# Row-index setup on the Pool engine, PSUM placement of the conditioning select tree and its mask, the buffer for the last fused step, and the schedule of the weight-rounding pieces

A Trainium2 kernel in raw Bass, reviewed for correctness before it was run.

## The reference

~~~python
import numpy as np
import jax
import jax.numpy as jnp
def _softmax(x, axis=-1):
    return jax.nn.softmax(x, axis=axis)
def _gelu(x):
    return jax.nn.gelu(x, approximate=True)
def _silu(x):
    return jax.nn.silu(x)
def _sigmoid(x):
    return jax.nn.sigmoid(x)
def _layernorm(x, axis=-1, eps=1e-05):
    m = jnp.mean(x, axis=axis, keepdims=True)
    v = jnp.var(x, axis=axis, keepdims=True)
    return (x - m) / jnp.sqrt(v + eps)
def _scatter_add(tgt, idx, src, axis=0):
    return tgt.at[idx].add(src)
def _segment_sum(src, seg, n):
    return jax.ops.segment_sum(src, seg, n)
kernel_name = 'mk_adaln_ffn_d1_seqx_r8_cbd707'
def setup_inputs(seed: int=0):
    np.random.seed(seed)
    _w = jnp.asarray
    def _rec_inputs():
        import jax
        import jax.numpy as jnp
        _rk = jax.random.key(seed)
        x = -0.000125 + 0.9999 * jax.random.normal(jax.random.fold_in(_rk, 1), (32, 32, 256), jnp.float32)
        _lenS = 32 - jax.random.randint(jax.random.fold_in(_rk, 7), (32,), 0, max(1, 32 // 4) + 1, jnp.int32)
        _lenS2 = 32 - jax.random.randint(jax.random.fold_in(_rk, 8), (32,), 0, max(1, 32 // 4) + 1, jnp.int32)
        itok_B_0_7 = jax.random.randint(jax.random.fold_in(_rk, 11), (32,), 0, 8, jnp.int32)
        fside_8xS_0 = -0.00162727 + 0.0609077 * jax.random.normal(jax.random.fold_in(_rk, 12), (8, 32), jnp.float32)
        return (x, itok_B_0_7, fside_8xS_0)
    x, itok_B_0_7, fside_8xS_0 = _rec_inputs()
    def _L0_cond_setup():
        import jax, jax.numpy as jnp
        import numpy as np
        B, C, T = (64, 32, 256)
        D, N = (32, 8)
        key = jax.random.key(seed)
        k_x, k_s, k_w, k_b = jax.random.split(key, 4)
        scale = 1.0 / np.sqrt(C)
        x = jax.random.normal(k_x, (B, C, T), dtype=jnp.float32)
        subjects = jax.random.randint(k_s, (B,), 0, N, dtype=jnp.int64)
        weights = jax.random.normal(k_w, (N, C, D), dtype=jnp.float32) * scale
        bias = jax.random.normal(k_b, (N, D), dtype=jnp.float32) * scale
        return {'x': x, 'subjects': subjects, 'weights': weights, 'bias': bias}
    _L0_cond_all = _L0_cond_setup()
    _L0_cond_in = {k: v for k, v in _L0_cond_all.items() if k in ('weights',)}
    del _L0_cond_all
    def _L0_ffn_setup():
        import jax, jax.numpy as jnp
        import numpy as np
        B, S, H, I = (1, 64, 256, 768)
        def _quantized_matmul(x, w, scale):
            wq = w.astype(jnp.float8_e4m3fn).astype(x.dtype)
            y = jnp.einsum('bsi,io->bso', x, wq)
            return y * scale
        key = jax.random.key(seed)
        ks = jax.random.split(key, 7)
        return {'x': jax.random.normal(ks[0], (B, S, H), dtype=jnp.float32), 'gate_w': jax.random.normal(ks[1], (H, I), dtype=jnp.float32) * 0.02, 'up_w': jax.random.normal(ks[2], (H, I), dtype=jnp.float32) * 0.02, 'down_w': jax.random.normal(ks[3], (I, H), dtype=jnp.float32) * 0.02, 'gate_scale': jax.random.uniform(ks[4], (I,), dtype=jnp.float32, minval=0.5, maxval=1.5), 'up_scale': jax.random.uniform(ks[5], (I,), dtype=jnp.float32, minval=0.5, maxval=1.5), 'down_scale': jax.random.uniform(ks[6], (H,), dtype=jnp.float32, minval=0.5, maxval=1.5)}
    _L0_ffn_all = _L0_ffn_setup()
    _L0_ffn_in = {k: v for k, v in _L0_ffn_all.items() if k in ('gate_w', 'up_w', 'down_w', 'gate_scale', 'up_scale', 'down_scale')}
    del _L0_ffn_all
    return {'x': x, 'itok_B_0_7': itok_B_0_7, 'fside_8xS_0': fside_8xS_0, 'L0_cond_weights': _L0_cond_in['weights'], 'L0_ffn_gate_w': _L0_ffn_in['gate_w'], 'L0_ffn_up_w': _L0_ffn_in['up_w'], 'L0_ffn_down_w': _L0_ffn_in['down_w'], 'L0_ffn_gate_scale': _L0_ffn_in['gate_scale'], 'L0_ffn_up_scale': _L0_ffn_in['up_scale'], 'L0_ffn_down_scale': _L0_ffn_in['down_scale']}
def reference(x, itok_B_0_7, fside_8xS_0, L0_cond_weights, L0_ffn_gate_w, L0_ffn_up_w, L0_ffn_down_w, L0_ffn_gate_scale, L0_ffn_up_scale, L0_ffn_down_scale):
    import jax
    import jax.numpy as jnp
    def _L0_cond_ref(x, subjects, weights, bias):
        import jax, jax.numpy as jnp
        import numpy as np
        B, C, T = (64, 32, 256)
        D, N = (32, 8)
        w = weights[subjects]
        b = bias[subjects]
        out = jnp.einsum('bct,bcd->bdt', x, w)
        out = out + b[:, :, None]
        return out
    def _L0_ffn_ref(x, gate_w, up_w, down_w, gate_scale, up_scale, down_scale):
        import jax, jax.numpy as jnp
        import numpy as np
        B, S, H, I = (1, 64, 256, 768)
        def _quantized_matmul(x, w, scale):
            wq = w.astype(jnp.float8_e4m3fn).astype(x.dtype)
            y = jnp.einsum('bsi,io->bso', x, wq)
            return y * scale
        gate = jax.nn.silu(_quantized_matmul(x, gate_w, gate_scale))
        up = _quantized_matmul(x, up_w, up_scale)
        fuse = gate * up
        return _quantized_matmul(fuse, down_w, down_scale)
    x = x + _L0_ffn_ref(_L0_cond_ref(x, itok_B_0_7, L0_cond_weights, fside_8xS_0), L0_ffn_gate_w, L0_ffn_up_w, L0_ffn_down_w, L0_ffn_gate_scale, L0_ffn_up_scale, L0_ffn_down_scale)
    return x
_drawn_inputs = setup_inputs
def setup_inputs(seed=0):
    import zlib
    import numpy as np
    out = dict(_drawn_inputs(seed))
    spreads = {}
    factors = {'fside_8xS_0': 8.0,
     'L0_ffn_gate_scale': 5.005,
     'L0_ffn_up_scale': 5.915,
     'L0_ffn_down_scale': 5.704}
    for name, (base, spread) in spreads.items():
        noise = np.random.default_rng([zlib.crc32(name.encode()), seed]).standard_normal(out[name].shape)
        drawn = base * np.exp(spread * noise) if base else spread * noise
        out[name] = jnp.asarray(drawn.astype(out[name].dtype))
    for name, factor in factors.items():
        out[name] = (out[name] * factor).astype(out[name].dtype)
    return out
~~~

## The kernel before

This version failed with a data race:

~~~text
RaceCondition: Serialization hazard (Pool instruction with Q7 core 0 writing SBUF partitions 32-47 then Pool instruction with Q7 core 2 writing SBUF partitions 32-47): the earlier instruction is Pool instruction #7 and engine Pool is only synchronized with Pool instructions through #4 when the current instruction issues; two Q7 cores both reading, or both writing, the same 16 SBUF partitions at the same time can corrupt data and hang the Pool engine (seen on trn2 hardware). Make the Pool engine wait for the earlier instruction's completion before it issues the current one.
Earlier instruction:
I-187 :  PL Iota out=[dt.float32@iota_p_set+32:[[1, 32], [1, 1]]] pattern=[[0, 1]] base=0 channel_multiplier=1  update:S[iota_made]++1
Current instruction:
I-191 :  PL TensorCopy wait:S[const_ld]>=16 out=[dt.float32r@bias_r_set:[[32, 128], [1, 32]]] in=[dt.float32@const_in_set+256:[[300, 128], [1, 32]]]  update:S[bias_hi_made]++1
~~~

~~~python
from contextlib import ExitStack
import concourse.bass as bass
from concourse import mybir
ALU = mybir.AluOpType
ACT = mybir.ActivationFunctionType
BF16 = mybir.dt.bfloat16
F32 = mybir.dt.float32
F32R = mybir.dt.float32r
I32 = mybir.dt.int32
U32 = mybir.dt.uint32
P = 128
def adaln_ffn(
    nc: bass.Bass,
    x: bass.AP,
    subjects: bass.AP,
    consts: bass.AP,
    weights: bass.AP,
    down_scale: bass.AP,
    out: bass.AP,
):
    B, C, T = out.shape
    D = C
    N = 8
    J = P // C
    G = B // J
    KC = T // P
    IC = weights.shape[0]
    HALVES = 2
    TOK = B * D // HALVES
    GH = G // HALVES
    GU = 2 * KC * P
    WCOL = GU + T
    STEPS = IC * HALVES
    LAG = 2
    SLOTS = 4
    BITS = 3
    PAIRS = N // 2
    LAST = 2
    LO_ROW = 32
    WARM = (8, 2, 1, 1)
    STEP = [(i, n) for i in range(IC - 3) for n in range(HALVES)] + [(i, n) for n in range(HALVES)
                                                                     for i in range(IC - 3, IC)]
    HALF_DONE = [max(s for s, (_, m) in enumerate(STEP) if m == n) for n in range(HALVES)]
    assert TOK == 512 and B * C == G * P and weights.shape[2] == WCOL
    EXPONENT = 0x7F800000
    LEAST = 2.0 ** -6
    BELOW = 1.0 - 2.0 ** -15
    SHIFT = 2.0 ** (23 - 3)
    BIAS = N * D
    SCALES = BIAS + D
    CONSTS = SCALES + 2 * IC
    FLAT = G
    out_rows = out.rearrange("(g j) c t -> (j c) g t", j=J)
    with ExitStack() as ctx:
        def sb(name, shape, dt=F32):
            return ctx.enter_context(nc.sbuf_tensor(name, shape, dt))
        def ps(name, shape):
            return ctx.enter_context(nc.psum_tensor(name, shape, F32))
        def sem(name):
            return ctx.enter_context(nc.semaphore(name))
        x_sb = sb("x_sb", [P, G, T])
        subj_i = sb("subj_i", [P, G + B], I32)
        const_in = sb("const_in", [P, CONSTS])
        cond_rep = const_in[:, 0:BIAS].rearrange("p (q e d) -> p q e d", e=2, d=D)
        bias_in = const_in[:, BIAS:BIAS + D]
        scale_col = const_in[:, SCALES:CONSTS]
        down_sc = sb("down_sc", [P, T])
        w_in = sb("w_in", [P, IC, WCOL])
        w_big = sb("w_big", [P, IC, WCOL])
        w_q = sb("w_q", [P, IC, WCOL], F32R)
        bit_of = sb("bit_of", [P, BITS], I32)
        iota_p = sb("iota_p", [P, 1])
        big_least = sb("big_least", [P, 1])
        warm = sb("warm", [P, P], BF16)
        ones_f = sb("ones_f", [P, P])
        ones_r = sb("ones_r", [P, P], F32R)
        pick_b = sb("pick_b", [P, B])
        cond_bd = sb("cond_bd", [P, G, P])
        bits_sb = sb("bits_sb", [P, BITS - 1, G], I32)
        bias_r = sb("bias_r", [P, D], F32R)
        bias_tok = sb("bias_tok", [P, B, D], F32R)
        h_hi = sb("h_hi", [P, HALVES, KC, TOK], F32R)
        h_lo = sb("h_lo", [P, HALVES, KC, TOK], F32R)
        silu = sb("silu", [P, 2, TOK])
        f_hi = sb("f_hi", [P, SLOTS, TOK], F32R)
        f_lo = sb("f_lo", [P, SLOTS, TOK], F32R)
        y_sc = sb("y_sc", [P, G, T])
        res = sb("res", [P, G, T])
        acc = ps("acc", [P, 4, 512])
        gu = ps("gu", [P, 2, 2, 512])
        warm_ps = gu[:, 0, 0]
        tree = [gu[:, 0, 1].rearrange("p (q g d) -> p q g d", g=GH, d=D),
                gu[:, 1, 0].rearrange("p (q g d) -> p q g d", g=GH, d=D)]
        bits = [gu[:, 1, 1, 0:G].bitcast(I32), bits_sb[:, 0], bits_sb[:, 1]]
        subj_in = sem("subj_in")
        const_ld = sem("const_ld")
        down_sc_ld = sem("down_sc_ld")
        x_ld = [sem(f"x_ld{n}") for n in range(HALVES)]
        w_ld = [sem(f"w_ld{i}") for i in range(IC)]
        warm_set = sem("warm_set")
        iota_made = sem("iota_made")
        ones_set = sem("ones_set")
        least_set = sem("least_set")
        bit_set = sem("bit_set")
        bd_zeroed = sem("bd_zeroed")
        bits_made = sem("bits_made")
        bias_pick_made = sem("bias_pick_made")
        tree_even = [sem(f"tree_even{n}") for n in range(HALVES)]
        tree_level = [sem(f"tree_level{n}") for n in range(HALVES)]
        cond_placed = [sem(f"cond_placed{n}") for n in range(HALVES)]
        bias_hi_made = sem("bias_hi_made")
        bias_lo_made = sem("bias_lo_made")
        bias_placed = sem("bias_placed")
        ones_made = sem("ones_made")
        h_made = sem("h_made")
        h_hi_made = sem("h_hi_made")
        h_lo_made = sem("h_lo_made")
        quant_power = sem("quant_power")
        quant_big = sem("quant_big")
        sum_dve = sem("sum_dve")
        sum_pool = sem("sum_pool")
        quant_dve = sem("quant_dve")
        quant_pool = sem("quant_pool")
        gate_made = sem("gate_made")
        up_made = sem("up_made")
        silu_made = sem("silu_made")
        fuse_made = sem("fuse_made")
        f_hi_made = sem("f_hi_made")
        f_lo_made = sem("f_lo_made")
        down_made = sem("down_made")
        y_made = sem("y_made")
        y_scaled = sem("y_scaled")
        res_dve = sem("res_dve")
        res_pool = sem("res_pool")
        stored = sem("stored")
        block = ctx.enter_context(nc.Block())
        GATE = KC * P
        BIGS = ((0, 0, GU), (1, 0, WCOL), (0, GU, WCOL)) + tuple((i, 0, WCOL) for i in range(2, IC))
        DVE_PIECES = ((0, 0, GATE), (0, GU, WCOL), (2, 0, WCOL), (1, GU, WCOL))
        POOL_PIECES = ((0, GATE, GU), (1, 0, GU)) + tuple((i, 0, WCOL) for i in range(3, IC))
        def big_count(i, lo):
            return 1 + [b for b, (t, l, h) in enumerate(BIGS) if t == i and l <= lo < h][0]
        def wait_quant(eng, i, lo):
            for pieces, done in ((DVE_PIECES, quant_dve), (POOL_PIECES, quant_pool)):
                for e, (t, l, h) in enumerate(pieces):
                    if t == i and l <= lo < h:
                        eng.wait_ge(done, e + 1)
        @block.sync
        def _(sp):
            def load_x(n):
                sp.dma_start(x_sb[:, n * GH:(n + 1) * GH], x[n]).then_inc(x_ld[n], 16)
            def load_w(i):
                sp.dma_start(w_in[:, i], weights[i]).then_inc(w_ld[i], 16)
            sp.dma_start(const_in[:], consts).then_inc(const_ld, 16)
            load_x(0)
            load_w(1)
            load_x(1)
            for i in range(2, IC):
                load_w(i)
            sp.dma_start(down_sc[:], down_scale.partition_broadcast(P)).then_inc(down_sc_ld, 16)
            for m0, m1, pool_tiles, dve_tiles in ((0, 2, 1, 1), (2, 4, 2, 2), (4, 5, 3, 2), (5, 7, 4, 3), (7, 8, 4, 4)):
                sp.wait_ge(res_pool, pool_tiles)
                sp.wait_ge(res_dve, dve_tiles)
                sp.dma_start(out_rows[:, m0:m1], res[:, m0:m1]).then_inc(stored, 16)
            sp.wait_ge(stored, 16 * 5)
        @block.scalar
        def _(act):
            act.dma_start(subj_i[:], subjects).then_inc(subj_in, 16)
            act.dma_start(w_in[:, 0], weights[0]).then_inc(w_ld[0], 16)
            def big(b):
                i, lo, hi = BIGS[b]
                act.wait_ge(quant_power, 1 + max(i, 0 if b == 0 else 1))
                nc.scalar.activation(w_big[:, i, lo:hi], w_big[:, i, lo:hi], ACT.Relu, bias=big_least[:],
                                     scale=BELOW * SHIFT).then_inc(quant_big, 1)
            nc.scalar.preload_act_table(ACT.Silu)
            act.wait_ge(const_ld, 16)
            nc.scalar.copy(tree[0][:, 2:PAIRS], cond_rep[:, 2:PAIRS, 0].unsqueeze(2).to_broadcast([P, 2, GH, D])
                           ).then_inc(tree_even[0], 1)
            nc.scalar.copy(tree[1], cond_rep[:, :, 0].unsqueeze(2).to_broadcast([P, PAIRS, GH, D])
                           ).then_inc(tree_even[1], 1)
            def place(n):
                groups = slice(n * GH, (n + 1) * GH)
                act.wait_ge(tree_level[n], BITS)
                for j in range(0, 2):
                    rows = slice(j * C, (j + 1) * C)
                    nc.scalar.copy(cond_bd[rows, groups, j * D:(j + 1) * D],
                                   tree[n][rows, 0]).then_inc(cond_placed[n], 1)
            def high_of_h(n, k):
                act.wait_ge(h_made, KC * n + k + 1)
                nc.scalar.copy(h_hi[:, n, k], acc[:, KC * n + k]).then_inc(h_hi_made, 1)
            act.wait_ge(bd_zeroed, 1)
            act.wait_ge(least_set, 1)
            place(0)
            big(0)
            high_of_h(0, 0)
            big(1)
            place(1)
            high_of_h(0, 1)
            big(2)
            high_of_h(1, 0)
            high_of_h(1, 1)
            def silu_of(s):
                act.wait_ge(gate_made, s + 1)
                if s >= 2:
                    act.wait_ge(fuse_made, s - 1)
                i = STEP[s][0]
                nc.scalar.activation(silu[:, s % 2], gu[:, s % 2, 0], ACT.Silu,
                                     scale=scale_col[:, i:i + 1]).then_inc(silu_made, 1)
            def round_of(s, cols, count):
                act.wait_ge(fuse_made, count)
                if s >= SLOTS:
                    act.wait_ge(down_made, s - SLOTS + 1)
                nc.scalar.copy(f_hi[:, s % SLOTS, cols], gu[:, s % 2, 1, cols]).then_inc(f_hi_made, 1)
            for s in range(STEPS):
                silu_of(s)
                if s < IC - 2:
                    big(s + 3)
                if s < STEPS - 1:
                    round_of(s, slice(0, TOK), s + 1)
            for q in range(LAST):
                round_of(STEPS - 1, slice(q * TOK // LAST, (q + 1) * TOK // LAST), STEPS + q)
        @block.gpsimd
        def _(pool):
            for r in range(0, P, LO_ROW):
                nc.gpsimd.iota(iota_p[r:r + LO_ROW], [[0, 1]], base=0, channel_multiplier=1,
                               allow_small_or_imprecise_dtypes=True).then_inc(iota_made, 1)
            pool.wait_ge(const_ld, 16)
            nc.gpsimd.tensor_copy(bias_r[:], bias_in).then_inc(bias_hi_made, 1)
            pool.wait_ge(bias_hi_made, 1)
            nc.gpsimd.tensor_tensor(bias_r[LO_ROW:2 * LO_ROW], bias_in[LO_ROW:2 * LO_ROW],
                                    bias_r[LO_ROW:2 * LO_ROW].bitcast(F32), ALU.subtract).then_inc(bias_lo_made, 1)
            pool.wait_ge(bias_pick_made, 1)
            pool.wait_ge(bias_lo_made, 1)
            for n in range(HALVES):
                batches = slice(n * TOK // D, (n + 1) * TOK // D)
                shape = [P, TOK // D, D]
                nc.gpsimd.tensor_tensor(bias_tok[:, batches], pick_b[:, batches].unsqueeze(2).to_broadcast(shape),
                                        bias_r[:].bitcast(F32).unsqueeze(1).to_broadcast(shape),
                                        ALU.mult).then_inc(bias_placed, 1)
            for e, (i, lo, hi) in enumerate(POOL_PIECES):
                pool.wait_ge(quant_big, big_count(i, lo))
                nc.gpsimd.tensor_tensor(w_in[:, i, lo:hi], w_in[:, i, lo:hi], w_big[:, i, lo:hi],
                                        ALU.add).then_inc(sum_pool, 1)
                pool.wait_ge(sum_pool, e + 1)
                nc.gpsimd.tensor_tensor(w_q[:, i, lo:hi], w_in[:, i, lo:hi], w_big[:, i, lo:hi],
                                        ALU.subtract).then_inc(quant_pool, 1)
            for m, scaled in ((1, 1), (2, 2), (4, 3), (5, 4)):
                pool.wait_ge(x_ld[m // GH], 16)
                pool.wait_ge(y_scaled, scaled)
                nc.gpsimd.tensor_tensor(res[:, m], y_sc[:, m], x_sb[:, m], ALU.add).then_inc(res_pool, 1)
        @block.vector
        def _(dve):
            def power(i, lo=0, hi=WCOL):
                dve.wait_ge(w_ld[i], 16)
                nc.vector.tensor_scalar(w_big[:, i, lo:hi].bitcast(U32), w_in[:, i, lo:hi].bitcast(U32), EXPONENT,
                                        0, ALU.bitwise_and, ALU.bitwise_or).then_inc(quant_power, 1)
            def add_big(e):
                i, lo, hi = DVE_PIECES[e]
                dve.wait_ge(quant_big, big_count(i, lo))
                nc.vector.tensor_tensor(w_in[:, i, lo:hi], w_in[:, i, lo:hi], w_big[:, i, lo:hi],
                                        ALU.add).then_inc(sum_dve, 1)
            def take_big(e):
                i, lo, hi = DVE_PIECES[e]
                dve.wait_ge(sum_dve, e + 1)
                nc.vector.tensor_tensor(w_q[:, i, lo:hi], w_in[:, i, lo:hi], w_big[:, i, lo:hi],
                                        ALU.subtract).then_inc(quant_dve, 1)
            nc.vector.memset(warm[:].bitcast(U32), 0).then_inc(warm_set, 1)
            nc.vector.memset(ones_f[:], 1.0).then_inc(ones_set, 1)
            nc.vector.memset(big_least[:], LEAST * SHIFT).then_inc(least_set, 1)
            for k in range(BITS):
                nc.vector.memset(bit_of[:, k:k + 1], 1 << k).then_inc(bit_set, 1)
            nc.vector.memset(cond_bd[:], 0.0).then_inc(bd_zeroed, 1)
            dve.wait_ge(ones_set, 1)
            nc.vector.tensor_copy(ones_r[:], ones_f[:]).then_inc(ones_made, 1)
            dve.wait_ge(subj_in, 16)
            dve.wait_ge(bit_set, BITS)
            nc.vector.tensor_tensor(bits[0], subj_i[:, 0:G], bit_of[:, 0:1].to_broadcast([P, G]),
                                    ALU.bitwise_and).then_inc(bits_made, 1)
            nc.vector.tensor_tensor(bits_sb[:], subj_i[:, 0:G].unsqueeze(1).to_broadcast([P, BITS - 1, G]),
                                    bit_of[:, 1:BITS].unsqueeze(2).to_broadcast([P, BITS - 1, G]),
                                    ALU.bitwise_and).then_inc(bits_made, 1)
            dve.wait_ge(iota_made, P // LO_ROW)
            nc.vector.tensor_tensor(pick_b[:], subj_i[:, FLAT:FLAT + B], iota_p[:].to_broadcast([P, B]),
                                    ALU.is_equal).then_inc(bias_pick_made, 1)
            def select(n):
                groups = slice(n * GH, (n + 1) * GH)
                for k in range(BITS):
                    left = PAIRS >> k
                    if k == 0:
                        dve.wait_ge(tree_even[n], 2 - n)
                        to = tree[n]
                        data = cond_rep[:, :, 1].unsqueeze(2).to_broadcast([P, PAIRS, GH, D])
                    else:
                        dve.wait_ge(tree_level[n], k)
                        step = 1 << (k - 1)
                        to = tree[n][:, 0:PAIRS:2 * step]
                        data = tree[n][:, step:PAIRS:2 * step]
                    mask = bits[k][:, groups].unsqueeze(1).unsqueeze(3).to_broadcast([P, left, GH, D])
                    nc.vector.copy_predicated(to, mask, data).then_inc(tree_level[n], 1)
            def place(n):
                groups = slice(n * GH, (n + 1) * GH)
                dve.wait_ge(tree_level[n], BITS)
                for j in range(2, J):
                    rows = slice(j * C, (j + 1) * C)
                    nc.vector.tensor_copy(cond_bd[rows, groups, j * D:(j + 1) * D],
                                          tree[n][rows, 0]).then_inc(cond_placed[n], 1)
            dve.wait_ge(const_ld, 16)
            nc.vector.tensor_copy(tree[0][:, 0:2], cond_rep[:, 0:2, 0].unsqueeze(2).to_broadcast([P, 2, GH, D])
                                  ).then_inc(tree_even[0], 1)
            dve.wait_ge(bits_made, 2)
            select(0)
            dve.wait_ge(bd_zeroed, 1)
            place(0)
            power(0)
            power(1)
            select(1)
            place(1)
            add_big(0)
            take_big(0)
            def rest_of_h(n):
                for k in range(KC):
                    dve.wait_ge(h_hi_made, KC * n + k + 1)
                    nc.vector.tensor_tensor(h_lo[:, n, k], acc[:, KC * n + k], h_hi[:, n, k].bitcast(F32),
                                            ALU.subtract).then_inc(h_lo_made, 1)
            rest_of_h(0)
            rest_of_h(1)
            power(2)
            def fuse_of(s, cols):
                dve.wait_ge(up_made, s + 1)
                dve.wait_ge(silu_made, s + 1)
                i = STEP[s][0]
                nc.vector.scalar_tensor_tensor(
                    gu[:, s % 2, 1, cols], gu[:, s % 2, 1, cols], scale_col[:, IC + i:IC + i + 1],
                    silu[:, s % 2, cols], ALU.mult, ALU.mult).then_inc(fuse_made, 1)
            def rest_of(s, cols, count):
                dve.wait_ge(f_hi_made, count)
                if s >= SLOTS:
                    dve.wait_ge(down_made, s - SLOTS + 1)
                nc.vector.tensor_tensor(f_lo[:, s % SLOTS, cols], gu[:, s % 2, 1, cols],
                                        f_hi[:, s % SLOTS, cols].bitcast(F32),
                                        ALU.subtract).then_inc(f_lo_made, 1)
            whole = slice(0, TOK)
            def scale_y(m0, m1):
                col = (m0 % 2) * T
                nc.vector.tensor_tensor(y_sc[:, m0:m1],
                                        acc[:, m0 // 2, col:col + (m1 - m0) * T].rearrange("p (m t) -> p m t", t=T),
                                        down_sc[:].unsqueeze(1).to_broadcast([P, m1 - m0, T]),
                                        ALU.mult).then_inc(y_scaled, 1)
            def add_x(m, count):
                dve.wait_ge(y_scaled, count)
                nc.vector.tensor_tensor(res[:, m], y_sc[:, m], x_sb[:, m], ALU.add).then_inc(res_dve, 1)
            for s in range(STEPS - 1):
                fuse_of(s, whole)
                if s == 0:
                    add_big(1)
                    take_big(1)
                elif s == 2:
                    take_big(2)
                elif s == 3:
                    add_big(3)
                    take_big(3)
                rest_of(s, whole, s + 1)
                if s == 0:
                    power(3)
                elif s == 1:
                    add_big(2)
                elif s == 3:
                    power(4)
                elif s == 4:
                    power(5)
            dve.wait_ge(down_sc_ld, 16)
            for n in range(HALVES):
                dve.wait_ge(x_ld[n], 16)
            dve.wait_ge(down_made, HALF_DONE[0] + 1)
            scale_y(0, 2)
            scale_y(2, 4)
            add_x(0, 1)
            pieces = [slice(q * TOK // LAST, (q + 1) * TOK // LAST) for q in range(LAST)]
            for q in range(LAST):
                fuse_of(STEPS - 1, pieces[q])
            for q in range(LAST):
                rest_of(STEPS - 1, pieces[q], STEPS + q)
            add_x(3, 2)
            dve.wait_ge(y_made, 2)
            scale_y(4, 5)
            scale_y(5, 6)
            dve.wait_ge(y_made, 4)
            scale_y(6, 8)
            add_x(6, 5)
            add_x(7, 5)
        @block.tensor
        def _(pe):
            def keep_warm(count):
                for _ in range(count):
                    nc.tensor.matmul(warm_ps, warm[:], warm[:].unsqueeze(1).to_broadcast([P, TOK // P, P]), start=True, stop=True)
            pe.wait_ge(warm_set, 1)
            keep_warm(WARM[0])
            for k in range(BITS):
                pe.wait_ge(tree_level[0], k + 1)
                keep_warm(WARM[k + 1])
            for n in range(HALVES):
                pe.wait_ge(cond_placed[n], J)
                pe.wait_ge(x_ld[n], 16)
                for k in range(KC):
                    bank = acc[:, KC * n + k]
                    for g in range(GH):
                        nc.tensor.matmul(bank[:, g * P:(g + 1) * P], x_sb[:, n * GH + g, k * P:(k + 1) * P],
                                         cond_bd[:, n * GH + g], start=(g == 0), stop=False,
                                         skip_group_check=True)
                    if k == 0:
                        pe.wait_ge(ones_made, 1)
                        pe.wait_ge(bias_placed, n + 1)
                    nc.tensor.matmul(bank, ones_r[:], bias_tok[:, n * TOK // D:(n + 1) * TOK // D],
                                     start=False, stop=True, skip_group_check=True).then_inc(h_made, 1)
            GU_ORDER = (((0, 0), (1, 0), (0, 1), (1, 1)), ((0, 0), (0, 1), (1, 0), (1, 1)))
            def gate_up(s):
                i, n = STEP[s]
                if s >= 2:
                    pe.wait_ge(silu_made, s - 1)
                wait_quant(pe, i, 0)
                for v, part in GU_ORDER[s < 2]:
                    h, h_sem = ((h_hi, h_hi_made), (h_lo, h_lo_made))[v]
                    if part == 1 and v == 0 and i == 0:
                        wait_quant(pe, i, GATE)
                    if part == 1 and v == 0 and s >= 2:
                        pe.wait_ge(f_lo_made, s - 1)
                    for k in range(KC):
                        if s < 2:
                            pe.wait_ge(h_sem, KC * n + k + 1)
                        col = (part * KC + k) * P
                        last = nc.tensor.matmul(gu[:, s % 2, part], w_q[:, i, col:col + P], h[:, n, k],
                                                start=(v == 0 and k == 0), stop=(v == 1 and k == KC - 1))
                    if v == 1:
                        last.then_inc((gate_made, up_made)[part], 1)
            def down_tile(s, v, m):
                i, n = STEP[s]
                tile = n * GH + m
                return nc.tensor.matmul(acc[:, tile // 2, (tile % 2) * T:(tile % 2 + 1) * T],
                                        (f_hi, f_lo)[v][:, s % SLOTS, m * P:(m + 1) * P], w_q[:, i, GU:WCOL],
                                        start=(i == 0 and v == 0 and tile % 2 == 0),
                                        stop=(i == IC - 1 and v == 1), skip_group_check=True)
            def down(s):
                i, n = STEP[s]
                wait_quant(pe, i, GU)
                pe.wait_ge(f_hi_made, s + 1)
                for m in range(GH):
                    down_tile(s, 0, m)
                pe.wait_ge(f_lo_made, s + 1)
                for m in range(GH):
                    last = down_tile(s, 1, m)
                last.then_inc(down_made, 1)
            for s in range(STEPS):
                gate_up(s)
                if s >= LAG:
                    down(s - LAG)
            down(STEPS - 2)
            for q in range(LAST):
                pe.wait_ge(f_hi_made, STEPS + q)
                for m in range(q * GH // LAST, (q + 1) * GH // LAST):
                    down_tile(STEPS - 1, 0, m)
                pe.wait_ge(f_lo_made, STEPS + q)
                for m in range(q * GH // LAST, (q + 1) * GH // LAST):
                    down_tile(STEPS - 1, 1, m).then_inc(y_made, 1)
def _layouts(inputs):
    import numpy as np
    x = np.asarray(inputs["x"])
    subjects = np.asarray(inputs["itok_B_0_7"]).reshape(-1)
    bias = np.asarray(inputs["fside_8xS_0"])
    cond = np.asarray(inputs["L0_cond_weights"])
    gate, up, down = (np.asarray(inputs[f"L0_ffn_{n}_w"]) for n in ("gate", "up", "down"))
    scales = [np.asarray(inputs[f"L0_ffn_{n}_scale"]) for n in ("gate", "up")]
    b, c, t = x.shape
    n, _, d = cond.shape
    j = P // c
    g = b // j
    kc, ic = t // P, gate.shape[1] // P
    halves = x.reshape(2, g // 2, j, c, t).transpose(0, 2, 3, 1, 4).reshape(2, P, g // 2, t)
    own = np.repeat(subjects.reshape(g, j).T, c, axis=0)
    subj = np.concatenate([own, np.tile(subjects[None], (P, 1))], axis=1)
    cond_rows = np.tile(cond.transpose(1, 0, 2).reshape(c, n * d), (j, 1))
    bias_rows = np.zeros((P, d), bias.dtype)
    bias_rows[0:n] = bias
    bias_rows[32:32 + n] = bias
    scale_cols = np.concatenate([s.reshape(ic, P).T for s in scales], axis=1)
    consts = np.concatenate([cond_rows, bias_rows, scale_cols], axis=1)
    parts = [w.reshape(kc, P, ic, P).transpose(2, 1, 0, 3).reshape(ic, P, kc * P) for w in (gate, up)]
    weights = np.concatenate([*parts, down.reshape(ic, P, t)], axis=2)
    return {"x": halves, "subjects": subj, "consts": consts, "weights": weights,
            "down_scale": np.asarray(inputs["L0_ffn_down_scale"])}
def kernel(**inputs):
    import numpy as _np
    import concourse.bacc as _bacc
    from concourse import mybir as _mybir
    from concourse.bass_utils import run_bass_kernel_spmd as _run
    nc = _bacc.Bacc("TRN2", target_bir_lowering=False, num_devices=1)
    arrays, args = {}, []
    for name, a in _layouts(inputs).items():
        a = _np.ascontiguousarray(a)
        arrays[f"in_{name}_dram"] = a
        args.append(nc.dram_tensor(f"in_{name}_dram", a.shape, _mybir.dt.from_np(a.dtype), kind="ExternalInput").ap())
    shape = _np.asarray(inputs["x"]).shape
    args.append(nc.dram_tensor("out_0_dram", shape, _mybir.dt.float32, kind="ExternalOutput").ap())
    adaln_ffn(nc, *args)
    r = _run(nc, [arrays], core_ids=[0])
    return r.results[0]["out_0_dram"]
~~~

## The change

The kernel computes a per-subject linear layer, then a gated FFN with fp8-rounded weights, then a residual add, using hand-placed semaphores on all five engines. This version builds the row index with one full-height iota followed by an ordered rewrite of rows 32–63, so that Pool instructions with different core-to-partition maps never overlap. It lays the select tree across PSUM banks so that ScalarE and VectorE fill different banks, and it gives the last step an SBUF fuse buffer so that its two halves can be pipelined. It also moves some of the weight-rounding work to other steps of the main loop.

~~~diff
--- before.py
+++ after.py
@@ -81,18 +81,19 @@
         bias_tok = sb("bias_tok", [P, B, D], F32R)
         h_hi = sb("h_hi", [P, HALVES, KC, TOK], F32R)
         h_lo = sb("h_lo", [P, HALVES, KC, TOK], F32R)
         silu = sb("silu", [P, 2, TOK])
+        fuse_last = sb("fuse_last", [P, TOK])
         f_hi = sb("f_hi", [P, SLOTS, TOK], F32R)
         f_lo = sb("f_lo", [P, SLOTS, TOK], F32R)
         y_sc = sb("y_sc", [P, G, T])
         res = sb("res", [P, G, T])
         acc = ps("acc", [P, 4, 512])
         gu = ps("gu", [P, 2, 2, 512])
+        gu_flat = gu.rearrange("p s w c -> p (s w c)")
         warm_ps = gu[:, 0, 0]
-        tree = [gu[:, 0, 1].rearrange("p (q g d) -> p q g d", g=GH, d=D),
-                gu[:, 1, 0].rearrange("p (q g d) -> p q g d", g=GH, d=D)]
-        bits = [gu[:, 1, 1, 0:G].bitcast(I32), bits_sb[:, 0], bits_sb[:, 1]]
+        tree = [gu_flat[:, at:at + 512].rearrange("p (q g d) -> p q g d", g=GH, d=D) for at in (512 + 256, 3 * 512)]
+        bits = [acc[:, 3, 0:G].bitcast(I32), bits_sb[:, 0], bits_sb[:, 1]]
         subj_in = sem("subj_in")
         const_ld = sem("const_ld")
         down_sc_ld = sem("down_sc_ld")
         x_ld = [sem(f"x_ld{n}") for n in range(HALVES)]
@@ -144,8 +145,10 @@
             for pieces, done in ((DVE_PIECES, quant_dve), (POOL_PIECES, quant_pool)):
                 for e, (t, l, h) in enumerate(pieces):
                     if t == i and l <= lo < h:
                         eng.wait_ge(done, e + 1)
+        def fused(s):
+            return fuse_last if s == STEPS - 1 else gu[:, s % 2, 1]
         @block.sync
         def _(sp):
             def load_x(n):
                 sp.dma_start(x_sb[:, n * GH:(n + 1) * GH], x[n]).then_inc(x_ld[n], 16)
@@ -209,22 +212,27 @@
             def round_of(s, cols, count):
                 act.wait_ge(fuse_made, count)
                 if s >= SLOTS:
                     act.wait_ge(down_made, s - SLOTS + 1)
-                nc.scalar.copy(f_hi[:, s % SLOTS, cols], gu[:, s % 2, 1, cols]).then_inc(f_hi_made, 1)
+                nc.scalar.copy(f_hi[:, s % SLOTS, cols], fused(s)[:, cols]).then_inc(f_hi_made, 1)
             for s in range(STEPS):
                 silu_of(s)
-                if s < IC - 2:
+                if s < 2:
                     big(s + 3)
+                elif s in (3, 4):
+                    big(s + 2)
                 if s < STEPS - 1:
                     round_of(s, slice(0, TOK), s + 1)
             for q in range(LAST):
                 round_of(STEPS - 1, slice(q * TOK // LAST, (q + 1) * TOK // LAST), STEPS + q)
         @block.gpsimd
         def _(pool):
-            for r in range(0, P, LO_ROW):
-                nc.gpsimd.iota(iota_p[r:r + LO_ROW], [[0, 1]], base=0, channel_multiplier=1,
-                               allow_small_or_imprecise_dtypes=True).then_inc(iota_made, 1)
+            nc.gpsimd.iota(iota_p[:], [[0, 1]], base=0, channel_multiplier=1,
+                           allow_small_or_imprecise_dtypes=True).then_inc(iota_made, 1)
+            pool.wait_ge(iota_made, 1)
+            nc.gpsimd.iota(iota_p[LO_ROW:2 * LO_ROW], [[0, 1]], base=0, channel_multiplier=1,
+                           allow_small_or_imprecise_dtypes=True).then_inc(iota_made, 1)
+            pool.wait_ge(iota_made, 2)
             pool.wait_ge(const_ld, 16)
             nc.gpsimd.tensor_copy(bias_r[:], bias_in).then_inc(bias_hi_made, 1)
             pool.wait_ge(bias_hi_made, 1)
             nc.gpsimd.tensor_tensor(bias_r[LO_ROW:2 * LO_ROW], bias_in[LO_ROW:2 * LO_ROW],
@@ -278,9 +286,9 @@
                                     ALU.bitwise_and).then_inc(bits_made, 1)
             nc.vector.tensor_tensor(bits_sb[:], subj_i[:, 0:G].unsqueeze(1).to_broadcast([P, BITS - 1, G]),
                                     bit_of[:, 1:BITS].unsqueeze(2).to_broadcast([P, BITS - 1, G]),
                                     ALU.bitwise_and).then_inc(bits_made, 1)
-            dve.wait_ge(iota_made, P // LO_ROW)
+            dve.wait_ge(iota_made, 2)
             nc.vector.tensor_tensor(pick_b[:], subj_i[:, FLAT:FLAT + B], iota_p[:].to_broadcast([P, B]),
                                     ALU.is_equal).then_inc(bias_pick_made, 1)
             def select(n):
                 groups = slice(n * GH, (n + 1) * GH)
@@ -329,15 +337,15 @@
                 dve.wait_ge(up_made, s + 1)
                 dve.wait_ge(silu_made, s + 1)
                 i = STEP[s][0]
                 nc.vector.scalar_tensor_tensor(
-                    gu[:, s % 2, 1, cols], gu[:, s % 2, 1, cols], scale_col[:, IC + i:IC + i + 1],
+                    fused(s)[:, cols], gu[:, s % 2, 1, cols], scale_col[:, IC + i:IC + i + 1],
                     silu[:, s % 2, cols], ALU.mult, ALU.mult).then_inc(fuse_made, 1)
             def rest_of(s, cols, count):
                 dve.wait_ge(f_hi_made, count)
                 if s >= SLOTS:
                     dve.wait_ge(down_made, s - SLOTS + 1)
-                nc.vector.tensor_tensor(f_lo[:, s % SLOTS, cols], gu[:, s % 2, 1, cols],
+                nc.vector.tensor_tensor(f_lo[:, s % SLOTS, cols], fused(s)[:, cols],
                                         f_hi[:, s % SLOTS, cols].bitcast(F32),
                                         ALU.subtract).then_inc(f_lo_made, 1)
             whole = slice(0, TOK)
             def scale_y(m0, m1):
@@ -363,11 +371,10 @@
                 if s == 0:
                     power(3)
                 elif s == 1:
                     add_big(2)
-                elif s == 3:
+                elif s == 2:
                     power(4)
-                elif s == 4:
                     power(5)
             dve.wait_ge(down_sc_ld, 16)
             for n in range(HALVES):
                 dve.wait_ge(x_ld[n], 16)
~~~

## The check

The check is the build for the chip, then a run in the instruction-level simulator with its race detector on. The run must end, and the outputs must be finite and agree with the reference within bounds. The ways it can end:

A. it passes
B. a data race: two accesses to the same memory (SBUF, PSUM or DRAM) that nothing orders, a PSUM bank conflict among them
C. a semaphore race: a wait that different increments can meet, or an increment or clear that is not ordered with a wait and can change what the wait sees
D. deadlock or hang: instructions wait on each other for ever, whether the build finds the cycle, the simulator stops, or the run times out
E. NaN or inf turns up in an output or on the way
F. wrong values: finite, but they differ from the reference by more than the check allows
G. a read of memory that was never written or still holds another tile's data, or an access out of bounds
H. the build refuses the kernel: no space, an operand or instruction that the hardware rules do not allow, or a check of the builder such as low-precision accumulation
I. the chip stops the program with an error

## The review, before the run

Sizes: G=8, GH=4, KC=2, IC=6, TOK=512, WCOL=768, STEPS=12. `acc` and `gu` fill all eight PSUM banks. SBUF use is roughly 140 KiB per partition including `fuse_last`, so space is safe.

**Pool order.** The reported hazard was a Pool instruction starting at row 32 (core 0 on rows 32–47) followed by a full-height one (core 2 on the same rows).
- The second iota now sits between `pool.wait_ge(iota_made, 1)` and `pool.wait_ge(iota_made, 2)`, so both transitions are ordered.
- The other row-32 instruction, the `bias_r` subtract, is fenced by `bias_hi_made` before and `bias_lo_made` after.
- All later Pool work is full height.
- `iota_made` totals 2 and VectorE waits for 2.

Values: rows 0–31 hold p, rows 32–63 hold p−32, and rows 64–127 hold 64 and up. The last group never matches a subject in 0–7, and its bias rows are zero anyway.

**Select tree.** `tree[0]` covers flat columns 768–1279.
- Pairs 0–1 lie in gu bank 1 (VectorE copy) and pairs 2–3 in gu bank 2 (ScalarE copy).
- `tree[1]` is gu bank 3, the mask is acc bank 3, and the warm-up matmuls use gu bank 0.
- `select(0)` needs `tree_even[0]` ≥ 2, which takes both writers. ScalarE may still be filling `tree[1]`, which is another bank.
- In `place`, ScalarE reads rows 0–63 and VectorE rows 64–127 of one bank. The Trainium skill's PSUM page says different 32-partition quadrants of one bank do not collide.
- A VectorE operand spanning two banks is legal; the one-bank limit is for matmul output.
- At k=0 only the mask is a PSUM input. At k=1 and 2 only the data is.

**Reuse of those banks.** PE writes acc bank 3 only after `cond_placed[1]` ≥ 4, two increments from each engine, all after the last mask read. Its `start=(g == 0)` clears the bank's written-bits, so the leftover mask is overwritten. `gate_up(0)` and `gate_up(1)` come later still in PE order.

**Last step.** `fuse_of(11)` reads gu bank 3 and writes `fuse_last`. ScalarE and the later VectorE subtract then read SBUF, so ScalarE no longer reads a bank that VectorE is using. `fuse_made`, `f_hi_made` and `f_lo_made` reach 11 after the loop, then 12 and 13. The waits `STEPS + q` are 12 and 13. Two 256-column pieces fill the whole buffer, each before any read of it.

**Rounding schedule.**
- `power` runs in tile order 0–5. `big(0..2)` precede the loop, `big(3)` and `big(4)` come at s=0,1, and `big(5)` and `big(6)` at s=3,4.
- `big(5)` needs `quant_power` ≥ 5. `power(4)` follows `rest_of(2)`, whose `f_hi_made` ≥ 3 ScalarE has already produced, so there is no cycle. `big(6)` likewise.
- `add_big(2)` needs `quant_big` ≥ 4, met by `big(3)` at s=0. Pool tiles 3, 4 and 5 need 5, 6 and 7, all supplied.
- PE's `gate_up(4)` needs `quant_dve` ≥ 3, from s=2. `down(2)` needs 4, from s=3 after `fuse_of(3)`, whose inputs come from the earlier `gate_up(3)`.

**Unchanged main loop.**
- The gate bank is guarded by `silu_made` ≥ s−1 and the up bank by `f_lo_made` ≥ s−1.
- `f_hi`/`f_lo` slots are guarded by `down_made` ≥ s−3.
- VectorE waits for `down_made` ≥ 9 before the last fuse. `down(8)` follows `gate_up(10)` and needs nothing later.
- `y_made` 2 and 4, `y_scaled` 1–5, the four tiles each for `res_pool` and `res_dve`, and `stored` 80 all agree.

**Numerics.** The rounding constants and hi/lo splits are untouched, and `fuse_last` keeps fp32.

Least trusted: the two-bank `tree[0]`, together with `gu.rearrange(...)` called on the tensor itself rather than on a slice, and the bank shared by two engines in `place`. The first two are build questions. The third rests on the quadrant split, which the rows honour.

Chances: A 82%, B 7%, C 1%, D 2%, E 0.5%, F 3%, G 1%, H 3%, I 0.5%.

Forecast: A.

## The result

The version passed the check. It also gave the right result on a Trainium2 chip.

## Why

**Pool instructions.** This is the only place where the printed runs decide. The version before stopped at "Pool instruction with Q7 core 0 writing SBUF partitions 32-47 then Pool instruction with Q7 core 2 writing SBUF partitions 32-47". An iota starting at row 32 put core 0 on rows 32–47, and the full-height `tensor_copy` into `bias_r` put core 2 there. The only wait between them was on `const_ld`, which does not order Pool instructions.

Now a full-height iota runs first, `pool.wait_ge(iota_made, 1)` fences it from the iota on rows 32–63, and `pool.wait_ge(iota_made, 2)` fences that one from the copy. Dropping the second wait would leave the same pair unordered. The row-32 subtract into `bias_r` already had `bias_hi_made` before it and `bias_lo_made` after it.

VectorE's wait changed from `P // LO_ROW`, which is 4, to 2, matching the two increments left. A wait of 4 would never be met; a wait of 1 could read rows 32–63 before their rewrite.

The index values stay right. Rows 32–39 hold 0–7 and meet the low parts of the bias. Rows 64 and up hold 64–127, which match no subject in 0–7.

**Select tree.** `tree[0]` starts at column 768, so VectorE's `tree[0][:, 0:2]` fills gu bank 1 and ScalarE's `tree[0][:, 2:PAIRS]` fills gu bank 2. Nothing orders these two copies against each other; only the bank split keeps them apart. At the old place both halves lay in gu bank 1. The Trainium skill's PSUM page counts two engines on one bank and quadrant as a collision even at different columns.

`select(0)` waits for both writers through `dve.wait_ge(tree_even[n], 2 - n)`. In `place`, both engines read one bank, ScalarE on rows 0–63 and VectorE on rows 64–127, so they hold different quadrants.

**Mask in acc bank 3.** `tree[1]` now fills gu bank 3, so the mask moved. PE first writes acc bank 3 after `pe.wait_ge(cond_placed[n], J)` with n=1, which follows the last mask read in `select(1)`. The first matmul there has `start=(g == 0)` true, so the leftover mask is overwritten.

**Last step.** `fuse_made` reaches 12 after the first half, and ScalarE may then round it while VectorE fuses the second half. VectorE still reads gu bank 3 for that. ScalarE reads `fused(s)[:, cols]`, which is `fuse_last` in SBUF, so no bank is shared. With the old source, ScalarE could have read gu bank 3 at the same time.

**Rounding schedule.** ScalarE's `big(5)` waits for `quant_power` ≥ 5, which is `power(4)`. VectorE runs `power(4)` after `rest_of(2)`, and `rest_of(2)` needs `f_hi_made` ≥ 3 from ScalarE's `round_of(2)`. `big(5)` now stands at s=3, behind that rounding.

The old code had `big(5)` at s=2, ahead of `round_of(2)`, and `power(4)` at VectorE's s=3, behind `rest_of(2)`. By code order ScalarE waits at `big(5)` for `power(4)`, while VectorE waits at `rest_of(2)` for `round_of(2)`: a cycle. `add_big(2)` needs `quant_big` ≥ 4, met at s=0.

**Not settled.** The four edits were tested together. The old bank overlaps and the old cycle come from reading the code; the earlier run stopped at the Pool race first. No run of a version with only the Pool waits is shown.

## On a chip

A simulator pass covers the simulator's rule for PSUM conflicts; it leaves open whether ScalarE and VectorE reading one bank in different quadrants in `place` stay clean on silicon. The skill's PSUM page reports that case as clean on trn2, and this version gave the right result on the chip; how many chip runs were made is not shown.

## The review in hindsight

The forecast of A was right. The deciding step was checking each edit against a counted semaphore or a bank number: both sides of the row-32 iota fenced, `tree[0]` at 768 split over two banks, `fuse_last` taking ScalarE off gu bank 3, and `big(5)` placed behind the rounding that VectorE needs before `power(4)`.

There are two small flaws. "SBUF use is roughly 140 KiB per partition" is high: the shapes sum to about 128 KiB, which leaves the conclusion unchanged.

The review also traced the new schedule without setting it beside the old one. The removed lines `if s < IC - 2:` with `big(s + 3)`, and `elif s == 3:` with `power(4)`, make a cycle at s=2. Seeing it would have shown that the schedule edit was needed for the kernel to finish.

The doubt about `gu.rearrange(...)` on the tensor itself was fairly marked as a build question, and the build accepted it.

## What to carry to other kernels

When a race report names one pair of Pool instructions, list every Pool instruction whose start partition differs from that of an earlier one on the same partitions, next to it or not, and check that Pool waits for the earlier one's completion. When instruction counts change, recount the waits on the same semaphore.

For two engines working at once in PSUM, compute the bank and 32-partition quadrant of each operand, since disjoint columns of one bank do not separate them. When work moves between steps of hand-ordered engines, write each engine's order around every wait and look for a cycle.
